# A change to a kernel

A Trainium2 kernel in raw Bass. Each change is traced through the code before it is run; then its result is given, and at the end why.

## The inputs

From the reference program:

~~~python
kernel_name = 'mk_seq_postln_d1_jaxref_r4_1a40e1'
_drawn_inputs = setup_inputs
def setup_inputs(seed: int=0):
    np.random.seed(seed)
    _w = jnp.asarray
    def _L0_attn_setup():
        import jax, jax.numpy as jnp
        import numpy as np
        import math
        B, N, E, D = (4, 2048, 256, 64)
        key = jax.random.key(seed)
        kx, kq, kk, kv, ko = jax.random.split(key, 5)
        x = jax.random.normal(kx, (B, N, E), dtype=jnp.float32)
        wq = jnp.sign(jax.random.normal(kq, (D, E), dtype=jnp.float32)) / math.sqrt(E)
        wk = jnp.sign(jax.random.normal(kk, (D, E), dtype=jnp.float32)) / math.sqrt(E)
        wv = jnp.sign(jax.random.normal(kv, (D, E), dtype=jnp.float32)) / math.sqrt(E)
        wo = jnp.sign(jax.random.normal(ko, (E, D), dtype=jnp.float32)) / math.sqrt(D)
        return {'x': x, 'wq': wq, 'wk': wk, 'wv': wv, 'wo': wo}
    _L0_attn_in = _L0_attn_setup()
    def _L0_ffn_setup():
        import jax, jax.numpy as jnp
        import numpy as np
        D_IN, D_HID = (256, 1024)
        def _ternary(key, shape):
            return jax.random.randint(key, shape, -1, 2).astype(jnp.float32)
        def _tlin(x, w, s):
            return jnp.einsum('bsi,oi->bso', x, w) * s
        key = jax.random.key(seed)
        ks = jax.random.split(key, 12)
        inv = lambda fan: 1.0 / np.sqrt(fan).astype(np.float32)
        return {'x': jax.random.normal(ks[0], (4, 512, D_IN), dtype=jnp.float32), 'w1_w': _ternary(ks[1], (D_HID, D_IN)), 'w1_s': jax.random.uniform(ks[2], (D_HID,), dtype=jnp.float32) * inv(D_IN), 'w2_w': _ternary(ks[3], (D_HID, D_IN)), 'w2_s': jax.random.uniform(ks[4], (D_HID,), dtype=jnp.float32) * inv(D_IN), 'h1_w': _ternary(ks[5], (D_HID, D_HID)), 'h1_s': jax.random.uniform(ks[6], (D_HID,), dtype=jnp.float32) * inv(D_HID), 'h2_w': _ternary(ks[7], (D_HID, D_HID)), 'h2_s': jax.random.uniform(ks[8], (D_HID,), dtype=jnp.float32) * inv(D_HID), 'w3_w': _ternary(ks[9], (D_IN, D_HID)), 'w3_s': jax.random.uniform(ks[10], (D_IN,), dtype=jnp.float32) * inv(D_HID)}
    _L0_ffn_in = _L0_ffn_setup()
    _d = {'L0_attn_x': _L0_attn_in['x'], 'L0_attn_wq': _L0_attn_in['wq'], 'L0_attn_wk': _L0_attn_in['wk'], 'L0_attn_wv': _L0_attn_in['wv'], 'L0_attn_wo': _L0_attn_in['wo'], 'L0_ffn_w1_w': _L0_ffn_in['w1_w'], 'L0_ffn_w1_s': _L0_ffn_in['w1_s'], 'L0_ffn_w2_w': _L0_ffn_in['w2_w'], 'L0_ffn_w2_s': _L0_ffn_in['w2_s'], 'L0_ffn_h1_w': _L0_ffn_in['h1_w'], 'L0_ffn_h1_s': _L0_ffn_in['h1_s'], 'L0_ffn_h2_w': _L0_ffn_in['h2_w'], 'L0_ffn_h2_s': _L0_ffn_in['h2_s'], 'L0_ffn_w3_w': _L0_ffn_in['w3_w'], 'L0_ffn_w3_s': _L0_ffn_in['w3_s']}
    _x0 = _d['L0_attn_x']
    _d['L0_attn_x'] = jax.random.normal(jax.random.fold_in(jax.random.key(seed), 1), (1, 4096, 256), dtype=_x0.dtype)
    del _x0
    return _d
def setup_inputs(seed=0):
    import zlib
    import numpy as np
    out = dict(_drawn_inputs(seed))
    spreads = {}
    factors = {'L0_ffn_w1_w': 8.0,
     'L0_ffn_w1_s': 8.0,
     'L0_ffn_w2_w': 8.0,
     'L0_ffn_w2_s': 8.0,
     'L0_ffn_h1_w': 8.0,
     'L0_ffn_h1_s': 8.0,
     'L0_ffn_h2_w': 8.0,
     'L0_ffn_h2_s': 8.0,
     'L0_ffn_w3_w': 8.0,
     'L0_ffn_w3_s': 8.0}
    for name, (base, spread) in spreads.items():
        noise = np.random.default_rng([zlib.crc32(name.encode()), seed]).standard_normal(out[name].shape)
        drawn = base * np.exp(spread * noise) if base else spread * noise
        out[name] = jnp.asarray(drawn.astype(out[name].dtype))
    for name, factor in factors.items():
        out[name] = (out[name] * factor).astype(out[name].dtype)
    return out
~~~

## The kernel

This version passes the check below. Parts that the changes do not touch are left out, as marked.

~~~python
import math
import concourse.bass as bass
from concourse import mybir
from contextlib import ExitStack
P = 128
TOK, E, D, HID = 4096, 256, 64, 1024
BLK = 512
NB = TOK // BLK
NP = NB // 2
TPB = BLK // P
EC = E // P
HC = HID // P
HALF = HID // 2
KH = HC // 2
# ... lines 15 to 18 left out
W1_AT, W2_AT = 0, EC * HID
NPROD = 7
USES = 18
SLOTS = 3
# ... lines 23 to 29 stand in the diff
    return sum(2 if kind == "sums" else 1 for kind, _ in BIT_ORDER[:upto])
WARM_START = 7
# ... lines 32 to 38 stand in the diff
def homes(p, l):
    a, b, c, d, e, f = quarters(p)
    return (a, b, c, d, e, f) if l == 0 else (f, e, b, a, c, d)
def slot_of(p, u):
# ... lines 43 to 49 left out
def build(nc, xT_in, xr_in, wkv_src, wq_in, wo_in, w1_in, w2_in, h1_in, h2_in, w3_src, sc_in, s3_in, out):
    f32, f32r, i32, u16 = mybir.dt.float32, mybir.dt.float32r, mybir.dt.int32, mybir.dt.uint16
    ALU, ACT, AX = mybir.AluOpType, mybir.ActivationFunctionType, mybir.AxisListType
    ctx = ExitStack()
    with ctx:
        def sem(name):
            return ctx.enter_context(nc.semaphore(name))
        width = {f32: 4, f32r: 4, i32: 4, mybir.dt.bfloat16: 2, mybir.dt.uint8: 1}
        first = -(-nc.sbuf_base // 32) * 32
        top = [first]
        def sb(name, shape, dt=f32):
            at = top[0]
            top[0] = at + -(-math.prod(shape[1:]) * width[dt] // 32) * 32
            assert top[0] <= nc.sbuf_usable_end
            return nc.alloc_sbuf_tensor_at(name, shape, dt, offset=at)
        def over(name, at, shape, dt=f32):
            return nc.alloc_sbuf_tensor_at(name, shape, dt, offset=at)
        w12 = sb("w12", [P, 2 * EC * HID], f32r)
        w3_at = top[0]
        w3 = sb("w3", [P, HC, E], f32r)
        ring = sb("ring", [P, SLOTS, KH, HALF], f32r)
        q_at = top[0]
        quarter = [sb(f"quarter{i}", [P, KH, BLK]) for i in range(6)]
        u_at = top[0]
        U = sb("U", [P, 2, KH, BLK])
        r_at = top[0]
        R = [sb(f"R{i}", [P, 2, KH, BLK], f32r) for i in range(SLOTS)]
        xr = sb("xr", [P, 4, TPB * E])
        x1T_at = top[0]
        x1T = [sb(f"x1T{i}", [P, 2, EC, BLK], f32r) for i in range(2)]
        qs_at = top[0]
        qs = [sb(f"qs{i}", [P, BLK], f32r) for i in range(2)]
        sg_at = top[0]
        sg = sb("sg", [P, 2, BLK])
        junk = sb("junk", [P, 2 * WCH], mybir.dt.uint8)
        T1s = sb("T1s", [2 * D, 2, E], f32r)
        s3b = sb("s3b", [P, E])
        sc = sb("sc", [P, 4, HC])
# ... lines 88 to 97 left out
        lowf = sb("lowf", [P, 4, BITS])
        fsum = sb("fsum", [1, FLAGS])
        flag = sb("flag", [1, FLAGS], i32)
# ... lines 101 to 106 left out
        wq = over("wq", q_at + 2 * 8192, [P, EC, 2 * D])
        wqr = over("wqr", q_at + 2 * 8192 + 1024, [P, EC, 2 * D], f32r)
        xT = [over(f"xT{f}", r_at + 4096 * f, [P, TPB * E]) for f in range(NB)]
        xhi = [over(f"xhi{i}", x1T_at + 4096 * i, [P, EC, BLK], f32r) for i in range(4)]
        xlo = [over(f"xlo{f}", r_at + 4096 * f, [P, TPB * E], f32r) for f in range(NB)]
        t2_at, c11_at = q_at + 4 * 8192, q_at + 5 * 8192
        unit_at = (t2_at, r_at + 2 * 16384, r_at + 2 * 16384 + 8192, u_at, u_at + 8192, w3_at, x1T_at, x1T_at + 8192)
        beside_at = (c11_at, c11_at + 2048, c11_at + 4096, c11_at + 6144, qs_at, qs_at + 2048, sg_at + 2048, sg_at)
        unit = [over(f"unit{i}", unit_at[i], [P, 4, HALF]) for i in range(NU)]
        beside = [over(f"beside{i}", beside_at[i], [P, HALF]) for i in range(NU)]
        scaled = U[:, 1, 2:4, :].rearrange("p a n -> p (a n)").rearrange("p (t e) -> p t e", e=E)
        ps = ctx.enter_context(nc.psum_tensor("ps", [P, 8, BLK], f32))
        A, B = 0, 4
        w12_dram = nc.dram_tensor("w12_dram", (P, 2 * EC * HID), f32, kind="Internal").ap()
        q_dram = nc.dram_tensor("q_dram", (P, NB - 4, BLK), f32, kind="Internal").ap()
        w3_dram = nc.dram_tensor("w3_dram", (P, HC * E), f32, kind="Internal").ap()
# ... lines 123 to 132 left out
        unit_in = [sem(f"unit_in{i}") for i in range(NU)]
        unit_out = [sem(f"unit_out{i}") for i in range(NU)]
# ... lines 135 to 137 left out
        combo_step, combos_made, bits_done = sem("combo_step"), sem("combos_made"), sem("bits_done")
        flagsum, fsum_done, flag_done = sem("flagsum"), sem("fsum_done"), sem("flag_done")
# ... lines 140 to 143 left out
        op_tile, op_ready, tr_ready = sem("op_tile"), sem("op_ready"), sem("tr_ready")
        trhi_done, trlo_done = sem("trhi_done"), sem("trlo_done")
        l1_tile, silu_done, h_made = sem("l1_tile"), sem("silu_done"), sem("h_made")
        t_done, hi_done, lo_done = sem("t_done"), sem("hi_done"), sem("lo_done")
        lo_tail, shift_half, shift_done = sem("lo_tail"), sem("shift_half"), sem("shift_done")
        prod, cp_done, add_done, gelu_done = sem("prod"), sem("cp_done"), sem("add_done"), sem("gelu_done")
# ... lines 150 to 176 left out
        def n_add(L, i, j):
            return 12 * L + 4 * i + j + 1
# ... lines 179 to 183 left out
        UNIT_STORED = 32
        def rows_bank(b):
            if b < NB - 2:
                return A + 2 * (b % 2)
            return B + 2 * (b % 2)
        def rows_of(b):
            at = rows_bank(b)
            return ps[:, at:at + 2, :].rearrange("p a n -> p (a n)").rearrange("p (t e) -> p t e", e=E)
        def tail_rows(q):
            return ps[:, (B + 2, B + 3, A, A + 1)[q], 0:E]
        def tiles_of(x):
            return x.rearrange("p (t c n) -> p c t n", c=EC, t=TPB)
# ... lines 196 to 203 stand in the diff
            sources = (h1_in, h2_in)
            def load_xT(f):
                sp.dma_start(xT[f][:, :], xT_in[:, f * TPB * E:(f + 1) * TPB * E]).then_inc(xT_here[f], 16)
            def store_q(b):
                sp.wait_ge(q_raw, b - 1)
                sp.dma_start(q_dram[:, b - 4, :], q_stage[b - 4][:, :]).then_inc(q_stored, 16)
            def load_q(b):
                sp.wait_ge(q_stored, 16 * (NB - 4))
                sp.dma_start(xr[:, b % 4, 0:BLK], q_dram[:, b - 4, :]).then_inc(xf_in[b % 4], 16)
            def load_rows(b):
                sp.dma_start(xr[:, b % 4, :], xr_in[:, b * TPB * E:(b + 1) * TPB * E]).then_inc(xf_in[b % 4], 16)
            def relay_w12(i):
                at = i * EC * HID
                sp.dma_start(w12_dram[:, at:at + EC * HID], (w1_in, w2_in)[i]).then_inc(w12_relayed[i], 16)
            def load_w12(i):
                at = i * EC * HID
                sp.wait_ge(w12_relayed[i], 16)
                sp.dma_start(w12[:, at:at + EC * HID].bitcast(f32), w12_dram[:, at:at + EC * HID]).then_inc(w12_in[i], 16)
            def relay_hidden(l):
                src = sources[l].rearrange("p (h i n) -> p h i n", h=2, i=KH)[:, :, :, 0:HALF]
                for h in range(2):
                    sp.dma_start(combos[:, l, 5 + h, :, :], src[:, h, :, :]).then_inc(hidden_relayed[l], 16)
            def load_unit(i):
                if i >= 6:
                    sp.wait_ge(l1_tile, 2 * HC * (i - 5))
                src = sources[i // KH].rearrange("p (h i n) -> p h i n", h=2, i=KH)[:, :, i % KH, :]
                sp.dma_start(unit[i][:, :, :].rearrange("p (h a) n -> p h (a n)", h=2), src).then_inc(unit_in[i], 16)
            def store_unit(i):
                sp.wait_ge(combos_made, i + 1)
                sp.dma_start(combos[:, i // KH, 0:4, i % KH, :], unit[i][:, :, :]).then_inc(unit_out[i], 16)
                sp.dma_start(combos[:, i // KH, 4, i % KH, :], beside[i][:, :]).then_inc(unit_out[i], 16)
            def load_ring(g):
                L, n = g // NPROD, g % NPROD
                if g >= SLOTS:
                    sp.wait_ge(prod, n_prod((g - SLOTS) // NPROD, (g - SLOTS) % NPROD, KH - 1))
                if L < 2 and n == 0:
                    sp.wait_ge(hidden_relayed[L], 32)
                if L < 2 and n == 2:
                    for i in range(L * KH, (L + 1) * KH):
                        sp.wait_ge(unit_out[i], UNIT_STORED)
                sp.dma_start(ring[:, g % SLOTS, :, :].bitcast(f32), combos[:, L % 2, combo_of[n], :, :]).then_inc(ring_in[g % SLOTS], 16)
            def store_block(b):
                if b == NB - 2:
                    sp.wait_ge(tail_norm, TPB)
                else:
                    sp.wait_ge(norm_done[1], b + 1)
                sp.dma_start(out[:, b * TPB * E:(b + 1) * TPB * E], xr[:, b % 4, :]).then_inc(stored[b % 2], 16)
            sp.dma_start(xT[0][:, 0:E], xT_in[:, 0:E]).then_inc(x_first, 16)
            sp.dma_start(xT[0][:, E:TPB * E], xT_in[:, E:TPB * E]).then_inc(xT_here[0], 16)
# ... lines 253 to 255 left out
            for dst, src in ((wo[:, :], wo_in), (sc[:, :, :], sc_in), (s3b[:, :], s3_in.partition_broadcast(P))):
                sp.dma_start(dst, src).then_inc(cst_in, 16)
# ... lines 258 to 284 left out
            sp.dma_start(w3_dram, w3_src).then_inc(w3_relayed, 16)
            for p in range(NP):
# ... lines 287 to 293 left out
                if p > 0:
                    store_block(2 * p - 1)
                    if p < NP - 1:
                        sp.wait_ge(stored[0], 16 * p)
                        load_q(2 * p + 2)
                load_ring(g + 5)
                if 0 < p < NP - 1:
                    sp.wait_ge(stored[1], 16 * p)
# ... lines 302 to 304 left out
                load_ring(g + 6)
                if p == 0:
                    store_unit(6)
                if p < NP - 1:
                    for b in (2 * p + 2, 2 * p + 3):
                        sp.wait_ge(qlo_done, b + 1)
                        load_rows(b)
                for n in range(7, 14 if p == NP - 1 else 17):
                    if p == 0 and n == 8:
                        store_unit(7)
                    load_ring(g + n)
                    if p == 0 and n == 9:
                        sp.wait_ge(w3_relayed, 16)
                        sp.wait_ge(unit_out[5], UNIT_STORED)
                        sp.wait_ge(bits_done, n_bits("sums", 5))
                        sp.dma_start(w3[:, :, :].rearrange("p k e -> p (k e)").bitcast(f32), w3_dram).then_inc(w3_in, 16)
            store_block(NB - 2)
            for q in range(TPB):
                sp.wait_ge(*((tile_norm[1], q + 1) if q < TPB - 1 else (last_norm[1], 1)))
                at = (NB - 1) * TPB * E + q * E
                sp.dma_start(out[:, at:at + E], xr[:, 3, q * E:(q + 1) * E]).then_inc(stored[1], 16)
            sp.wait_ge(stored[0], NP * 16)
            sp.wait_ge(stored[1], (NP - 1 + TPB) * 16)
        @block.gpsimd
        def _(pool):
# ... lines 330 to 337 left out
            nc.gpsimd.memset(lowf[:, :, :], 0.0).then_inc(made, 1)
            pool.wait_ge(made, 7)
            def combine(i):
                w11, w21, w12_, w22 = (unit[i][:, a, :] for a in range(4))
                pool.wait_ge(unit_in[i], 16)
                pool.wait_ge(bits_done, n_bits("whole", i))
                if i in (4, 5):
                    pool.wait_ge(op_ready, 1)
                if i >= 6:
                    pool.wait_ge(h_made, 2 * HC)
                nc.gpsimd.tensor_tensor(beside[i][:, :], w11, w21, ALU.subtract).then_inc(combo_step, 1)
                pool.wait_ge(combo_step, 3 * i + 1)
                nc.gpsimd.tensor_tensor(w21, w21, w22, ALU.add).then_inc(combo_step, 1)
                pool.wait_ge(combo_step, 3 * i + 2)
                nc.gpsimd.tensor_tensor(w11, w21, w11, ALU.subtract).then_inc(combo_step, 1)
                pool.wait_ge(combo_step, 3 * i + 3)
                nc.gpsimd.tensor_tensor(w12_, w12_, w11, ALU.subtract).then_inc(combos_made, 1)
# ... lines 355 to 384 left out
            def quarter_made(p, l, which, c):
                if l == 0:
                    pool.wait_ge(h_made, HC * (2 * p + which // 2) + KH * (which % 2) + c + 1)
                else:
                    pool.wait_ge(gelu_done, n_gelu(2 * p, (0, 1, 3, 2)[which], c))
            def differences(p, l):
                L = 2 * p + l
                x11, _, x12, x22, t2 = (quarter[i] for i in homes(p, l)[:5])
                for c in range(KH):
# ... lines 394 to 400 left out
                    elif p > 0:
                        pool.wait_ge(lo_done, n_split(p - 1, 16, c))
                    else:
                        pool.wait_ge(unit_out[0], UNIT_STORED)
                        pool.wait_ge(bits_done, n_bits("sums", 0))
# ... lines 406 to 416 left out
            combine(0)
            inverse_deviation_tilewise(0)
            combine(1)
            inverse_deviation(0, 1)
# ... lines 421 to 432 stand in the diff
                        combine(i)
                differences(p, 1)
                if p < NP - 1:
# ... lines 436 to 445 left out
        def _(act):
            taken = [0]
            def bits(src, s, col):
                if taken[0]:
                    act.wait_ge(bits_done, taken[0])
                taken[0] += 1
                n = math.prod(src.shape[1:])
                dst = junk[:, 0:n] if len(src.shape) == 2 else junk[:, 0:n].rearrange("p (a n) -> p a n", a=src.shape[1])
                nc.scalar.activation(dst, src, ACT.Copy, accum_out=lowf[:, s, col:col + 1]).then_inc(bits_done, 1)
            def bits_of_wq():
                bits(low_halves(wq[:, :, :].rearrange("p c n -> p (c n)")), 0, BITS - 1)
# ... lines 457 to 462 left out
                nc.scalar.copy(xhi[f % 4].rearrange("p c (t n) -> p c t n", t=TPB), tiles_of(xT[f])).then_inc(xhi_done, 1)
            def bits_of_w12(i):
                act.wait_ge(w12_in[i // EC], 16)
# ... lines 466 to 478 stand in the diff
            def raw_q(b):
                act.wait_ge(q_ready, b + 1)
                nc.scalar.copy(xr[:, b, 0:BLK] if b < 4 else q_stage[b - 4][:, :], ps[:, Q_BANK[b], :]).then_inc(q_raw, 1)
            def hi_of_q(b):
                if b < 2:
                    act.wait_ge(q_ready, b + 1)
                else:
                    act.wait_ge(op_ready, max(b - 2, 1))
                if b in (2, 3):
                    act.wait_ge(q_raw, b - 1)
                    act.wait_ge(unit_out[b + 2], UNIT_STORED)
                    act.wait_ge(bits_done, n_bits("sums", b + 2))
                elif b >= 4:
                    act.wait_ge(xf_in[b % 4], Q_HERE)
                nc.scalar.copy(qs[b % 2][:, :], ps[:, Q_BANK[b], :] if b < 2 else xr[:, b % 4, 0:BLK]).then_inc(qhi_done, 1)
            def hi_of_transposed(b, bank):
                act.wait_ge(tr_ready, b + 1)
                if b in (2, 3):
                    act.wait_ge(unit_out[b + 4], UNIT_STORED)
                for c in range(EC):
                    nc.scalar.copy(x1T[b % 2][:, 0, c, :], ps[:, bank + c, :]).then_inc(trhi_done, 1)
# ... lines 500 to 503 left out
            def silu(beta, j, base):
                act.wait_ge(l1_tile, 2 * HC * beta + 2 * j + 1)
                if beta > 0 or j >= 2:
                    act.wait_ge(h_made, HC * beta + j - 1)
                if beta == 2 and j == 0:
                    act.wait_ge(unit_out[6], UNIT_STORED)
                    act.wait_ge(unit_out[7], UNIT_STORED)
                nc.scalar.activation(sg[:, j % 2, :], ps[:, base + (2 * j) % 4, :], ACT.Silu, scale=sc[:, 0, j:j + 1]).then_inc(silu_done, 1)
            def slot_free(p, u):
# ... lines 513 to 516 left out
                if p < 0:
                    if u == USES - 1:
                        act.wait_ge(unit_out[1], UNIT_STORED)
                        act.wait_ge(unit_out[2], UNIT_STORED)
                elif u < 2 * NPROD:
                    act.wait_ge(prod, n_prod(2 * p + u // NPROD, u % NPROD, KH - 1))
                elif u < 16:
                    act.wait_ge(w3a, p + 1)
                elif u == 16:
# ... lines 526 to 528 left out
            def hi(p, u, c):
# ... lines 530 to 532 left out
                elif n in (2, 3, 4, 5):
                    act.wait_ge(t_done, n_t(L, t_of(n, c)))
                elif u < NPROD:
                    beta, at = {0: (2 * p, 0), 1: (2 * p, KH), 6: (2 * p + 1, KH)}[n]
                    act.wait_ge(h_made, HC * beta + at + c + 1)
# ... lines 538 to 541 left out
            def copy_out(L, i, j):
# ... lines 543 to 545 left out
                elif L > 0:
                    act.wait_ge(gelu_done, n_gelu(L - 1, 3 if i == 0 else 2, j))
                if i == 0 and L == 0:
                    act.wait_ge(unit_out[3], UNIT_STORED)
                if i == 2 and L == 0:
                    act.wait_ge(unit_out[4], UNIT_STORED)
                    act.wait_ge(bits_done, n_bits("sums", 4))
                if i == 2 and L % 2 == 0 and L > 0:
                    act.wait_ge(sum_done[1], L)
                nc.scalar.copy(U[:, 1 if i == 2 else 0, j, :], ps[:, B + j, :]).then_inc(cp_done, 1)
            def gelu(p, l, i, j):
# ... lines 557 to 559 left out
                if i == 0:
                    act.wait_ge(add_done, n_add(L, 0, j))
# ... lines 562 to 564 left out
                    elif p > 0:
                        act.wait_ge(lo_done, n_split(p - 1, 17, j))
                    else:
                        for i in range(KH):
                            act.wait_ge(unit_out[i], UNIT_STORED)
                elif i == 1:
                    act.wait_ge(prod, n_prod(L, 4, j))
                    src, dst = ps[:, B + j, :], t2
                    act.wait_ge(lo_done, n_split(p, u0 + 2, j))
                    act.wait_ge(t_done, n_t(L, 15))
                elif i == 2:
                    act.wait_ge(add_done, n_add(L, 1, j))
                    src, dst = U[:, 1, j, :], x11
                    act.wait_ge(lo_done, n_split(p, u0 + 3, j))
                else:
                    act.wait_ge(add_done, n_add(L, 2, j))
# ... lines 581 to 583 left out
            def hidden(p, l):
                L, u0 = 2 * p + l, NPROD * l
                more = p < NP - 1
                for j in range(KH):
                    copy_out(L, 0, j)
# ... lines 589 to 610 stand in the diff
                            hi_of_q(2 * p + 2 + i)
                        else:
                            hi_of_transposed(2 * p + 2 + i, A + 2 * i)
                for j in range(KH):
# ... lines 615 to 622 stand in the diff
                for j in range(KH):
                    gelu(p, l, 2, j)
                    hi(p, u0 + 7, j)
                if l == 1 and not more:
                    for c in range(KH):
# ... lines 628 to 633 stand in the diff
                        hi(p, u0 + 8, j)
                    elif not more:
                        hi(p, u0 + 10, j)
            nc.scalar.dma_start(wkv[:, :, :], wkv_src).then_inc(wkv_in, 16)
            nc.scalar.dma_start(wq[:, :, :], wq_in).then_inc(wq_here, 16)
# ... lines 639 to 642 left out
            nc.scalar.copy(wqr[:, :, :], wq[:, :, :]).then_inc(wq_rounded, 1)
# ... lines 644 to 653 left out
            bits_of_whole(0)
# ... lines 655 to 657 left out
            nc.scalar.activation(T1s[:, 0, :], ps[:, 3, 0:E], ACT.Copy, scale=CTX_SCALE).then_inc(t1_hi, 1)
# ... lines 659 to 664 left out
            bits_of_whole(1)
# ... lines 666 to 669 left out
            for j in range(HC):
                silu(0, j, A)
                if j == 0:
                    bits_of_whole(2)
                if j == 2:
                    bits_of_sums(0)
# ... lines 676 to 679 left out
                if j == 6:
                    bits_of_whole(3)
            for j in range(HC):
                silu(1, j, A)
                if j == 0:
# ... lines 685 to 695 stand in the diff
                if p < NP - 1:
                    beta = 2 * p + 2
                    for j in range(HC):
                        silu(beta, j, B)
                        hi(p, 15 + j // KH, j % KH)
                    for j in range(HC):
                        silu(beta + 1, j, B)
# ... lines 703 to 713 left out
        def _(dve):
            def flag_out(s):
                dve.wait_ge(flagsum, s + 1)
                nc.vector.tensor_reduce(fsum[:, s:s + 1], flag_at(s), AX.X, ALU.max).then_inc(fsum_done, 1)
                dve.wait_ge(fsum_done, s + 1)
                nc.vector.tensor_scalar(flag[:, s:s + 1], fsum[:, s:s + 1], 0.0, None, ALU.is_gt).then_inc(flag_done, 1)
            def lo_of_q(b):
                lower = slice(D, 2 * D)
                raw = ps[lower, Q_BANK[b], :] if b < 2 else xr[lower, b % 4, 0:BLK]
# ... lines 723 to 729 left out
            def lo_of_transposed(b, bank):
                for c in range(EC):
                    dve.wait_ge(trhi_done, b * EC + (c + 1))
                    nc.vector.tensor_tensor(x1T[b % 2][:, 1, c, :], ps[:, bank + c, :], x1T[b % 2][:, 0, c, :].bitcast(f32),
                                            ALU.subtract).then_inc(trlo_done, 1)
            def residual1(b, bank):
                dve.wait_ge(op_ready, b)
                dve.wait_ge(xf_in[b % 4], xf_rows(b))
                nc.vector.tensor_tensor(xr[:, b % 4, :], ps[:, bank:bank + 2, :].rearrange("p a n -> p (a n)"),
# ... lines 739 to 749 left out
            def stats(ln, b, n, tiles=range(TPB)):
# ... lines 751 to 754 left out
                elif b == 2:
# ... lines 756 to 773 left out
            def gate(p, beta, j, base):
                x11, x21, x12, x22 = homes(p, 0)[:4]
                dst = ((x11, x21), (x12, x22))[beta % 2][j // KH]
                dve.wait_ge(silu_done, HC * beta + j + 1)
                dve.wait_ge(l1_tile, 2 * HC * beta + 2 * j + 2)
                nc.vector.scalar_tensor_tensor(quarter[dst][:, j % KH, :], ps[:, base + (2 * j + 1) % 4, :], sc[:, 1, j:j + 1],
                                               sg[:, j % 2, :], ALU.mult, ALU.mult).then_inc(h_made, 1)
# ... lines 781 to 785 left out
            def add_first(L, j):
                dve.wait_ge(cp_done, n_copy(L, 0, j))
                dve.wait_ge(prod, n_prod(L, 1, j))
                nc.vector.tensor_tensor(U[:, 0, j, :], ps[:, A + j, :], U[:, 0, j, :], ALU.add).then_inc(add_done, 1)
            def add_fourth(L, j):
                dve.wait_ge(cp_done, n_copy(L, 2, j))
                dve.wait_ge(prod, n_prod(L, 5, j))
                nc.vector.tensor_tensor(U[:, 1, j, :], ps[:, A + j, :], U[:, 1, j, :], ALU.add).then_inc(add_done, 1)
            def add_third(L, j):
                dve.wait_ge(cp_done, n_copy(L, 1, j))
                dve.wait_ge(prod, n_prod(L, 6, j))
                nc.vector.tensor_tensor(U[:, 0, j, :], ps[:, A + j, :], U[:, 0, j, :], ALU.add).then_inc(add_done, 1)
            def hidden(p, l):
                L, u0 = 2 * p + l, NPROD * l
                more = p < NP - 1
                a, b = 2 * p + 2, 2 * p + 3
                if l == 0 and p > 0:
                    residual2(2 * p - 1)
# ... lines 804 to 809 stand in the diff
                    if j > 0:
                        lo(p, u0 + 3, j - 1)
                if l == 0 and p > 0:
# ... lines 813 to 821 left out
                if more:
                    for i in range(2):
                        if l == 0:
                            lo_of_q(a + i)
                        else:
                            lo_of_transposed(a + i, A + 2 * i)
                for j in range(KH):
                    lo(p, u0 + 6, j)
                for j in range(KH + 1):
                    if j < KH:
                        add_fourth(L, j)
                    if L == 0 and j == 1:
                        residual1(a, B)
                    if L == 0 and j == KH - 1:
                        residual1(b, B + 2)
                    if j > 0:
                        lo(p, u0 + 7, j - 1)
                if l == 0 and p > 0 and more:
# ... lines 840 to 848 stand in the diff
                if l == 1 and not more:
                    residual2(NB - 2)
                for j in range(KH + 1):
# ... lines 852 to 863 left out
            for f in range(NB):
# ... lines 865 to 867 left out
                nc.vector.tensor_copy(kv[f % 2][:, :], ps[:, f % 2, :]).then_inc(kv_out, 1)
                if f < NB - 1:
                    low_x(f)
                if f == 0:
                    flag_out(0)
# ... lines 873 to 875 left out
            nc.vector.tensor_copy(ET[:, :, :], ps[0:D, 2, 0:D].unsqueeze(1).broadcast_to([D, 2, D])).then_inc(et_out, 1)
# ... lines 877 to 879 left out
            nc.vector.scalar_tensor_tensor(T1s[:, 1, :], ps[:, 3, 0:E], CTX_SCALE, T1s[:, 0, :].bitcast(f32),
# ... lines 881 to 893 left out
            def attention_residual(q, y):
                dve.wait_ge(op_tile, q + 1)
                return nc.vector.tensor_tensor(y, ps[:, q, 0:E], y, ALU.add)
# ... lines 897 to 903 left out
            flag_out(1)
# ... lines 905 to 907 left out
            for j in range(HC):
                gate(0, 0, j, A)
# ... lines 910 to 917 left out
            for j in range(HC):
                if j == KH:
                    dve.wait_ge(q_stored, 16 * (NB - 4))
                gate(0, 1, j, A)
                if j == 0:
                    lo(0, 0, KH - 1)
                elif j <= KH:
                    lo(0, 1, j - 1)
                if j == 5:
                    flag_out(2)
            for p in range(NP):
                hidden(p, 0)
                hidden(p, 1)
                if p < NP - 1:
                    beta = 2 * p + 2
                    for j in range(HC):
                        gate(p + 1, beta, j, B)
# ... lines 935 to 938 left out
                    for j in range(HC):
                        gate(p + 1, beta + 1, j, B)
# ... lines 941 to 948 left out
        def _(pe):
            def q_pieces(pieces, view):
                for n in pieces:
# ... lines 952 to 959 left out
                    last = nc.tensor.matmul(ps[:, Q_BANK[b], :], wqr[:, c, :] if view is exact else wq[:, c, :], view(x),
# ... lines 961 to 963 left out
            def kv_products(f):
# ... lines 965 to 971 left out
                for q in range(TPB):
                    if f == 0 and q == 1:
                        pe.wait_ge(xT_here[0], 16)
                    for c in range(EC):
                        last = nc.tensor.matmul(ps[:, f % 2, q * P:(q + 1) * P], xt[:, q, c, :], wkv[:, c, :],
                                                start=c == 0, stop=c == EC - 1)
                last.then_inc(kv_ready, 1)
            def energy(f):
                pe.wait_ge(kv_out, f + 1)
                for q in range(TPB):
                    k, v = kv[f % 2][:, q * P:q * P + D], kv[f % 2][:, q * P + D:(q + 1) * P]
                    last = nc.tensor.matmul(ps[0:D, 2, 0:D], v, k, start=(f == 0 and q == 0),
                                            stop=(f == NB - 1 and q == TPB - 1))
                last.then_inc(et_ready, 1)
            def keep_clock(n, bank):
                for _ in range(n):
                    nc.tensor.matmul(ps[:, bank, :], zeros[:, 0:P], zeros[:, :], start=True, stop=True)
# ... lines 989 to 994 left out
            def attention_out(b, to):
# ... lines 996 to 998 left out
                last.then_inc(op_ready, 1)
            def transposed_tile(b, q, bank):
                y = xr[:, b % 4, :].rearrange("p (t e) -> p t e", e=E)
                for c in range(EC):
                    last = nc.tensor.transpose(ps[:, bank + c, q * P:(q + 1) * P], y[:, q, c * P:(c + 1) * P], ident[:, :])
                return last
            def transposes(b, bank):
                pe.wait_ge(norm_done[0], b)
                for q in range(TPB):
# ... lines 1008 to 1018 stand in the diff
            inexact = [None] * FLAGS
            def load_flag(s):
                pe.wait_ge(flag_done, s + 1)
# ... lines 1022 to 1026 left out
            def stages_from(s, stages):
                if s == len(stages):
                    return
                load_flag(s)
                with pe.If(inexact[s] == 0):
                    stages[s](exact)
                    stages_from(s + 1, stages)
                with pe.Else():
                    for n in range(s, len(stages)):
                        pe.wait_ge(flag_done, n + 1)
                        stages[n](plain)
            def l1_free(beta, t):
                p = beta // 2
                if t >= 4:
                    u = t - 4
                    pe.wait_ge(silu_done if u % 2 == 0 else h_made, HC * beta + u // 2 + 1)
                elif beta % 2 == 1:
                    pe.wait_ge(silu_done if t % 2 == 0 else h_made, HC * (beta - 1) + HC - 1 + t // 2)
                elif beta > 0:
                    pe.wait_ge(gelu_done, n_gelu(2 * p - 1, 1, t))
                elif t == 3:
                    pe.wait_ge(q_raw, NB - 2)
            def l1(beta, base, view, side=None):
                for t in range(2 * HC):
                    j, at = t // 2, (W1_AT, W2_AT)[t % 2]
# ... lines 1052 to 1054 left out
                    for n in range(2 * EC):
# ... lines 1056 to 1058 left out
                        w = view(w12[:, at + c * HID + j * P:at + c * HID + (j + 1) * P])
                        last = nc.tensor.matmul(ps[:, base + t % 4, :], w, view(x1T[beta % 2][:, part, c, :]),
# ... lines 1061 to 1064 left out
            def bank_free(p, l, n, j):
                L = 2 * p + l
                if n == 0 and l == 0:
# ... lines 1068 to 1070 left out
                    elif j == 0:
                        pe.wait_ge(h_made, 2 * HC * (p + 1))
                elif n == 0:
# ... lines 1074 to 1076 left out
                elif n == 1 and l == 0:
                    if j == 0:
                        if p == 0:
                            pe.wait_ge(h_made, 2 * HC)
                        else:
                            pe.wait_ge(w3_used, 2 * p)
                elif n == 1:
                    pe.wait_ge(add_done, n_add(L - 1, 2, j))
                elif n in (2, 3, 4):
                    pe.wait_ge(cp_done, n_copy(L, n - 2, j))
                elif n == 5:
                    pe.wait_ge(add_done, n_add(L, 0, j))
                    if p < NP - 1 and l == 1 and j == 0:
                        pe.wait_ge(trlo_done, EC * (2 * p + 4))
                else:
                    pe.wait_ge(add_done, n_add(L, 1, j))
            def product(p, l, n, view):
                L, u = 2 * p + l, NPROD * l + n
# ... lines 1095 to 1103 stand in the diff
                    for k in range(KH):
                        if j == 0:
                            pe.wait_ge(lo_done, n_split(p, u, k))
                        w = view(ring[:, g % SLOTS, k, j * P:(j + 1) * P])
                        for part in range(2):
                            last = nc.tensor.matmul(ps[:, bank + j, :], w, view(R[slot_of(p, u)][:, part, k, :]),
                                                    start=n in (0, 1, 5) and k == 0 and part == 0,
# ... lines 1111 to 1121 stand in the diff
                        transposes(a + i, A + 2 * i)
                product(p, l, 4, view)
                product(p, l, 5, view)
                if l == 0 and more:
                    for i in range(2):
                        pe.wait_ge(gelu_done, n_gelu(L, 1, 2 * i + 1))
# ... lines 1128 to 1134 stand in the diff
                product(p, l, 6, view)
            def w3_half(b, half, view):
                p, u = b // 2, 14 + 2 * (b % 2) + half
                at = {14: 0, 15: KH, 16: KH, 17: 0}[u]
                first = u in (14, 16)
                slot = R[slot_of(p, u)]
                if first and b < NB - 2:
                    for j in range(2 * (b % 2), 2 * (b % 2) + 2):
                        pe.wait_ge(add_done, n_add(2 * p + 1, 2, j))
                elif first:
                    for j in range(2 * (b % 2), 2 * (b % 2) + 2):
                        pe.wait_ge(gelu_done, n_gelu(2 * p + 1, 1, j))
                for k in range(KH):
                    pe.wait_ge(lo_done, n_split(p, u, k))
                    w = view(w3[:, at + k, :])
# ... lines 1150 to 1160 left out
            def w3_last(view):
                p, L = NP - 1, 2 * NP - 1
                def tile(u, q):
                    first = u == 16
                    slot, at = R[slot_of(p, u)], KH if first else 0
                    if first:
                        pe.wait_ge(*((gelu_done, n_gelu(L, 1, 2 + q)) if q < 2 else (add_done, n_add(L, 2, q - 2))))
                    for k in range(KH):
                        if q == 0:
                            pe.wait_ge(*((lo_tail, k + 1) if first else (lo_done, n_split(p, 16, k))))
                        for part in range(2):
                            last = nc.tensor.matmul(tail_rows(q), view(slot[:, part, k, q * P:(q + 1) * P]), view(w3[:, at + k, :]),
# ... lines 1173 to 1183 left out
            flag_sum(0)
            kv_products(1)
            energy(0)
            def front(view):
# ... lines 1188 to 1198 left out
                pe.wait_ge(fsum_done, 1)
                nc.tensor.matmul(ps[:, 3, 0:E], ET[:, :, :].rearrange("p a d -> p (a d)"), wo[:, :],
# ... lines 1201 to 1203 left out
                for q in range(TPB):
                    attention_tile(0, q, ps[:, q, 0:E]).then_inc(op_tile, 1)
# ... lines 1206 to 1212 left out
                flag_sum(1)
# ... lines 1214 to 1216 left out
                attention_half(1).then_inc(op_ready, 1)
# ... lines 1218 to 1220 left out
            def attention_half(h):
                pe.wait_ge(qlo_done, 2)
                pe.wait_ge(q_raw, 4 + h)
                for q in (2 * h, 2 * h + 1):
                    last = attention_tile(1, q, ps[:, 4 + h, q % 2 * E:(q % 2 + 1) * E])
                return last
            def first_l1(view):
# ... lines 1228 to 1231 left out
                def flag_side(t):
                    if t == HC + 4:
                        pe.wait_ge(trlo_done, 2 * EC)
# ... lines 1235 to 1241 stand in the diff
                    if p > 0:
                        hidden(p, 0, view)
                        hidden(p, 1, view)
                    if p < NP - 1:
                        l1(2 * p + 2, B, view)
# ... lines 1247 to 1249 left out
                        l1(2 * p + 3, B, view)
# ... lines 1251 to 1253 left out
            with pe.If(inexact[FLAGS - 1] == 0):
# ... lines 1255 to 1257 left out
def kernel(**inputs):
# ... lines 1259 to 1264 left out
    arrays = {
# ... lines 1266 to 1272 left out
        "h1T": get("ffn_h1_w").T.reshape(HC, P, HID).transpose(1, 0, 2).reshape(P, HC * HID),
        "h2T": get("ffn_h2_w").T.reshape(HC, P, HID).transpose(1, 0, 2).reshape(P, HC * HID),
        "w3T": get("ffn_w3_w").T.reshape(HC, P, E).transpose(1, 0, 2).reshape(P, HC * E),
        "scales": np.stack([get("ffn_" + n).reshape(HC, P) for n in ("w1_s", "w2_s", "h1_s", "h2_s")]).transpose(2, 0, 1),
# ... lines 1277 to 1285 left out
~~~

## The check

Each version is built for the chip and then run in the instruction-level simulator with its race detector on. The run must end, and the outputs must be finite and agree with the reference within bounds. A version can fail by a data race, a semaphore race, a deadlock, NaN or inf, wrong values, a read of memory that it has not written, or a refusal by the build. The simulator fills memory that was never written with NaN and refuses most reads of bytes that still belong to an earlier tile.

## Change 1, to the kernel above

~~~diff
--- before.py
+++ after.py
@@ -23,7 +23,7 @@
 NU = 2 * KH
 BITS = 3 * KH
 BIT_ORDER = [("wq", 0), ("whole", 0), *[("w12", i) for i in range(4)], ("whole", 1), ("whole", 2), ("sums", 0), ("whole", 3),
-             ("sums", 1), ("sums", 2), ("sums", 3), ("whole", 4), ("whole", 5), ("sums", 4),
+             ("sums", 1), ("whole", 4), ("sums", 2), ("sums", 3), ("whole", 5), ("sums", 4),
              ("whole", 6), ("whole", 7), ("sums", 5), ("sums", 6), ("sums", 7), ("w3", 0), ("w3", 1)]
 def n_bits(what, i):
     upto = BIT_ORDER.index((what, i)) + 1
@@ -32,7 +32,7 @@
 TR1_AFTER = 4
 ACT_TILES = (2, 3)
 Q_BETWEEN = 4
-FLAGS = 5
+FLAGS = 7
 Q_BANK = (4, 5, 6, 7, 5, 4, 5, 3)
 def quarters(p):
     return (0, 1, 2, 3, 4, 5) if p % 2 == 0 else (1, 0, 3, 2, 5, 4)
@@ -196,8 +196,8 @@
         def low_halves(ap):
             return ap.bitcast(u16).rearrange("p (n two) -> p n two", two=2)[:, :, 0]
         def flag_at(s):
-            bank = (A + 3, A, B + 3, B + 3, B)[s]
-            return ps[0:1, bank, 0:(1, BITS, BITS, BITS, 4 * BITS)[s]]
+            bank = (A + 3, A, B + 3, A + 3, B + 3, A + 3, B)[s]
+            return ps[0:1, bank, 0:(1, 4, KH, 2 * KH, KH, 2 * KH, 4 * BITS)[s]]
         block = ctx.enter_context(nc.Block())
         @block.sync
         def _(sp):
@@ -421,12 +421,11 @@
             pool.wait_ge(norm_done[0], 1)
             combine(2)
             combine(3)
+            combine(4)
             for p in range(NP):
                 differences(p, 0)
                 if p > 0:
                     inverse_deviation(1, 2 * p)
-                else:
-                    combine(KH)
                 further_differences(p, 0)
                 if p == 0:
                     for i in range(KH + 1, NU):
@@ -466,13 +465,13 @@
                 bits(low_halves(w12[:, i * WCH:(i + 1) * WCH]), 0, i)
             def bits_of_whole(i):
                 act.wait_ge(unit_in[i], 16)
-                bits(unit[i][:, 0:3:2, :].bitcast(u16).rearrange("p a (n two) -> p a n two", two=2)[:, :, :, 0], 1 + i // KH, 3 * (i % KH))
+                bits(unit[i][:, 0:3:2, :].bitcast(u16).rearrange("p a (n two) -> p a n two", two=2)[:, :, :, 0], 1 + i // KH, i % KH)
             def bits_of_sums(i, parts=range(2)):
                 act.wait_ge(combos_made, i + 1)
                 if 0 in parts:
-                    bits(low_halves(unit[i][:, :, :].rearrange("p a n -> p (a n)")), 1 + i // KH, 3 * (i % KH) + 1)
+                    bits(low_halves(unit[i][:, :, :].rearrange("p a n -> p (a n)")), 1 + i // KH, KH + 2 * (i % KH))
                 if 1 in parts:
-                    bits(low_halves(beside[i][:, :]), 1 + i // KH, 3 * (i % KH) + 2)
+                    bits(low_halves(beside[i][:, :]), 1 + i // KH, KH + 2 * (i % KH) + 1)
             def bits_of_w3(h):
                 act.wait_ge(w3_in, 16)
                 bits(low_halves(w3[:, h * KH:(h + 1) * KH, :].rearrange("p k e -> p (k e)")), 3, h)
@@ -589,22 +588,23 @@
                     hi(p, u0 + 2, j)
                 if L == 0:
                     bits_of_whole(5)
+                if L == 1:
+                    bits_of_sums(7)
                 for j in range(KH):
                     gelu(p, l, 0, j)
                     hi(p, u0 + 3, j)
-                if L == 0:
-                    bits_of_sums(4)
-                    bits_of_whole(6)
                 for j in range(KH):
                     copy_out(L, 1, j)
                     hi(p, u0 + 4, j)
+                    if L == 0 and 1 <= j <= 2:
+                        bits_of_sums(4, range(j - 1, j))
                 if L == 0:
-                    bits_of_whole(7)
+                    bits_of_whole(6)
                 for j in range(KH):
                     copy_out(L, 2, j)
                     hi(p, u0 + 5, j)
                 if L == 0:
-                    bits_of_sums(5)
+                    bits_of_whole(7)
                 if more:
                     for i in range(2):
                         if l == 0:
@@ -615,8 +615,7 @@
                     gelu(p, l, 1, j)
                     hi(p, u0 + 6, j)
                 if L == 0:
-                    bits_of_sums(6)
-                    bits_of_sums(7)
+                    bits_of_sums(5)
                 if L == 1:
                     for h in range(2):
                         bits_of_w3(h)
@@ -628,6 +627,8 @@
                         hi(p, u0 + 8, c)
                     for c in range(KH):
                         hi(p, u0 + 9, c)
+                if L == 0:
+                    bits_of_sums(6)
                 for j in range(KH):
                     gelu(p, l, 3, j)
                     if l == 0:
@@ -685,11 +686,11 @@
                     bits_of_sums(1)
                 if j < KH:
                     hi(0, 1, j)
-                if j == 3:
+                if j == 1:
+                    bits_of_whole(4)
+                if j == 4:
                     bits_of_sums(2)
-                if j == 5:
-                    bits_of_sums(3)
-            bits_of_whole(4)
+            bits_of_sums(3)
             for p in range(NP):
                 hidden(p, 0)
                 hidden(p, 1)
@@ -804,6 +805,10 @@
                     stats(1, 2 * p - 1, 2 * p)
                 for j in range(KH):
                     lo(p, u0 + 2, j)
+                    if L == 0 and j == 1:
+                        flag_out(3)
+                    if L == 1 and j == KH - 1:
+                        flag_out(5)
                 for j in range(KH + 1):
                     if j < KH:
                         add_first(L, j)
@@ -840,9 +845,9 @@
                     residual1(a, B)
                     residual1(b, B + 2)
                 if L == 0:
-                    flag_out(3)
+                    flag_out(4)
                 if p == 0 and l == 1:
-                    flag_out(4)
+                    flag_out(6)
                 if l == 1 and not more:
                     for c in range(KH):
                         lo(p, u0 + 8, c)
@@ -1008,11 +1013,11 @@
                     last = transposed_tile(b, q, bank)
                 last.then_inc(tr_ready, 1)
             def flag_sum(s):
-                pe.wait_ge(bits_done, (n_bits("wq", 0), n_bits("w12", 3), n_bits("sums", KH - 1), n_bits("sums", NU - 1), n_bits("w3", 1))[s])
-                if s == 0:
-                    at = lowf[:, 0, BITS - 1:BITS]
-                elif s < FLAGS - 1:
-                    at = lowf[:, s - 1, :]
+                pe.wait_ge(bits_done, n_bits(*(("wq", 0), ("w12", 3), ("whole", KH - 1), ("sums", KH - 1), ("whole", NU - 1),
+                                               ("sums", NU - 1), ("w3", 1))[s]))
+                if s < FLAGS - 1:
+                    row, col, n = ((0, BITS - 1, 1), (0, 0, 4), (1, 0, KH), (1, KH, 2 * KH), (2, 0, KH), (2, KH, 2 * KH))[s]
+                    at = lowf[:, row, col:col + n]
                 else:
                     at = lowf[:, :, :].rearrange("p s c -> p (s c)")
                 nc.tensor.matmul(flag_at(s), ones[:, :], at, start=True, stop=True).then_inc(flagsum, 1)
@@ -1095,9 +1100,17 @@
                 g = NPROD * L + n
                 bank = B if n in (0, 2, 3, 4) else A
                 for j in range(KH):
+                    if L == 0 and n == 0 and j == KH - 1:
+                        pe.wait_ge(h_made, 2 * HC)
+                        flag_sum(3)
                     if L == 0 and n == 6 and j == KH - 1:
                         pe.wait_ge(sum_done[0], 3)
-                        flag_sum(3)
+                        flag_sum(4)
+                    if L == 1 and n == 1 and j == 0:
+                        pe.wait_ge(add_done, n_add(0, 2, KH - 1))
+                        flag_sum(5)
+                    if L < 2 and n == 1 and j == KH - 1:
+                        pe.wait_ge(fsum_done, 4 + 2 * L)
                     bank_free(p, l, n, j)
                     if j == 0:
                         pe.wait_ge(ring_in[g % SLOTS], 16 * (g // SLOTS + 1))
@@ -1111,11 +1124,17 @@
                                                     stop=n in (1, 4, 6) and k == KH - 1 and part == 1, skip_group_check=True)
                     last.then_inc(prod, 1)
             def hidden(p, l, view):
+                without_sums(p, l, view)
+                with_sums(p, l, view)
+            def without_sums(p, l, view):
+                product(p, l, 0, view)
+                product(p, l, 1, view)
+            def with_sums(p, l, view):
                 L = 2 * p + l
                 more = p < NP - 1
                 a, b = 2 * p + 2, 2 * p + 3
-                for n in range(4):
-                    product(p, l, n, view)
+                product(p, l, 2, view)
+                product(p, l, 3, view)
                 if more and l == 1:
                     for i in range(2):
                         pe.wait_ge(add_done, n_add(L, 0, 2 * i + 1))
@@ -1128,7 +1147,7 @@
                         attention_out(a + i, lambda q, at=B + 2 * i: ps[:, at + q // 2, q % 2 * E:(q % 2 + 1) * E])
                 if p == 0 and l == 1:
                     pe.wait_ge(gelu_done, n_gelu(L, 1, 0))
-                    flag_sum(4)
+                    flag_sum(6)
                 if not more and l == 1:
                     w3_half(NB - 2, 0, view)
                     w3_half(NB - 2, 1, view)
@@ -1235,7 +1254,8 @@
                         flag_sum(2)
                 l1(0, A, view, side)
                 l1(1, A, view, flag_side)
-            stages_from(0, (front, first_l1, lambda view: hidden(0, 0, view), lambda view: hidden(0, 1, view)))
+            stages_from(0, (front, first_l1, lambda view: without_sums(0, 0, view), lambda view: with_sums(0, 0, view),
+                            lambda view: without_sums(0, 1, view), lambda view: with_sums(0, 1, view)))
             load_flag(FLAGS - 1)
             def rest(view):
                 for p in range(NP):
~~~

### Trace

**Step 1. The hunks in order.**
- BIT_ORDER: `whole 4` moves up to sit after `sums 1`. The tail `whole 6, whole 7, sums 5, sums 6, sums 7, w3` is unchanged. `n_bits` counts on semaphore `bits_done` shift.
- `FLAGS` goes 5 to 7. `fsum` and `flag` grow by two words.
- `flag_at`: banks (3, 0, 7, 3, 7, 3, 4), widths (1, 4, 4, 8, 4, 8, 48).
- Pool: `combine(4)` moves before `differences(0, 0)`.
- `bits_of_whole` and `bits_of_sums`: new columns of `lowf`.
- ACT `hidden`: sums 4 is split over the `copy_out(L, 1, j)` loop, whole 6 comes after it, whole 7 after `copy_out(L, 2, j)`, sums 5 after the `gelu 1` loop, sums 6 after `gelu 2`, sums 7 in L = 1.
- ACT silu(1) loop: whole 4 at j = 1, sums 2 at j = 4, sums 3 after the loop.
- DVE: `flag_out(3)` and `(5)` in the `lo(p, u0+2, j)` loop, then 4 and 6 later.
- PE: `flag_sum` table, new flag sums in `product`, a wait on `fsum_done`, `hidden` split in two, six stages.

**Step 2. Counts of `bits_done`.** "sums" counts 2, all else 1. Cumulative: wq 1, whole0 2, w12 3 to 6, whole1 7, whole2 8, sums0 10, whole3 11, sums1 13, whole4 14, sums2 16, sums3 18, whole5 19, sums4 21, whole6 22, whole7 23, sums5 25, sums6 27, sums7 29, w3 30 and 31. The ACT program order is: silu(0) with whole2, sums0, whole3; silu(1) with sums1 (j=0), whole4 (j=1), sums2 (j=4); sums3; then whole5, sums4 in two parts, whole6, whole7, sums5, sums6; in L=1 sums7 and w3. The order agrees with the table.

**Step 3. Columns of `lowf`.** Row 1 or 2: whole at 0..3, sums at 4 + 2(i%4) and the next, so 4..11. BITS is 12, so it fits. Row 0 has w12 at 0..3 and wq at 11. `flag_sum` slices (0,11,1), (0,0,4), (1,0,4), (1,4,8), (2,0,4), (2,4,8) match the `flag_at` widths. While flag 2 reads row 1 columns 0..3, ACT writes only columns 4 and up. Closed.

**Step 4. Bank 3 for flag 3.** PE at L=0, n=0, j=3 runs `pe.wait_ge(h_made, 2 * HC)`, 16, so the last l1 gate has read bank 3. Product 0 writes banks 4..7. DVE reduces bank 3 in `flag_out(3)`, and product 1 at j=3 waits `fsum_done` 4 before writing bank 3. For L=1, `flag_sum(5)` waits `n_add(0, 2, KH-1)` and product 1 j=3 waits `fsum_done` 6. Both are ordered.

**Step 5. Does each stage find its flag?** Flag 3 is summed in stage 2, flag 4 in stage 3 (n=6), flag 5 in stage 4. Products 0 and 1 use `combos[5 + h]`, the first output half of both halves, which are unit rows 0 and 2, the rows that `bits_of_whole` reads. The split by stage is sound in values.

**Step 6. `combine(4)` earlier.** It waits `unit_in[4]`, count 14 and `op_ready` 1. Count 14 comes at silu(1, 1), which needs l1 tiles and nothing from `differences(0, 0)`. Where SP issues `load_unit(4)` is left out, so its place cannot be checked.

**Step 7. Sums 3 next to `copy_out(0, 0, 0)`.** unit[3] lies on U[:, 0]. Part 1 of sums 3 waits for the count that part 0 made, so the read of unit[3] has finished before U[:, 0] is written. Closed by `act.wait_ge(bits_done, taken[0])`.

**Step 8. Readers of the "sums" counts that ACT itself waits on.** The sums moved later, so each ACT wait has to lie after the increments.
- `copy_out` with i=2, L=0 waits sums 4, count 21. Sums 4 part 0 runs at j=1 and part 1 at j=2 of the previous loop. Met.
- `hi_of_q(b)`, b in (2, 3), runs
  `act.wait_ge(bits_done, n_bits("sums", b + 2))`.
  For b=2: sums 4, 21. Met.
  For b=3: sums 5, count 25.

Where is `hi_of_q(3)` called? In `hidden(0, 0)`: `if more: for i in range(2): if l == 0: ... hi_of_q(2 * p + 2 + i)`, which gives b=2 and then b=3. The lines before it are now
`if L == 0: bits_of_whole(7)`,
where the old code had `bits_of_sums(5)`. The new `bits_of_sums(5)` follows the `gelu(p, l, 1, j)` loop, which comes after `hi_of_q`.

**Step 9. Following b=3.** When ACT reaches the wait, `taken[0]` is 23. `bits_done` is incremented only in `bits`, by ACT activations; no printed line on another engine increments it. The wait asks for 25. The two missing increments are `bits_of_sums(5)` parts 0 and 1, which stand behind this wait in ACT's own stream. ACT therefore stops for ever. Old version: 19 at whole 5, whole 6 and 7 before sums 5, all before `hi_of_q`, so it was met.

Is there a way past it? `unit_out[5]` is a separate semaphore and does not help. The wait sits outside any PE branch, and p=0, l=0 is traversed on every run.

**Step 10. Does anything fail sooner?** Reaching that point needs products 0 to 3, flag 3 and `combine(4)`, which steps 4 to 7 let through. `beside[5]` lies on qs[1], which `hi_of_q(3)` would overwrite before sums 5 reads it, but the wait prevents that write. After the stall, `qlo_done` 4 never comes, SP stops at `load_rows(3)`, and PE stops waiting for `bits_done` or lo parts.

The other moved waits: SP's w3 load waits sums 5 (25) only after `load_ring(9)`, which would have been fine; `hi_of_transposed` in L=1 follows sums 6 and 7 in program order.

**Step 11. Forecast.** The self-wait of ACT at `hi_of_q(3)`, 25 asked against 23 possible, is certain on every schedule and comes before any wrong value could reach an output. The unseen place of `load_unit(4)` could only add another stall. The version is expected to deadlock.

Verdict before the run: it deadlocks (chance of passing: 2 in 100).

### Result

The version deadlocked.

~~~text
DeadlockException: Deadlock detected!
simulate(): machine quiescent with 12 timeline(s) still parked — deadlock:
  Core 0: ACT waits for an instruction of its own.
  The program has branches, so an instruction said to be still to come may never run.
  Core 0: ACT is stuck at I-1275 (TensorCopy, kernel.py:492): bits_done (Sem152) is 23 and must be >= 25. ACT I-1306 (Activation, kernel.py:453) would add 1, but comes 18 instructions after this wait, on the same engine; 7 more instructions would add to it.
  Core 0: SP is stuck at I-223 (DMACopy, kernel.py:214): qlo_done (Sem165) is 3 and must be >= 4. DVE I-3191 (TensorTensor, kernel.py:725) would add 1, but DVE is stuck at it; 4 more instructions would add to it.
  Core 0: PL is stuck at I-546 (TensorTensor, kernel.py:396): gelu_done (Sem183) is 4 and must be >= 13. ACT I-1279 (Activation, kernel.py:582) would add 1, but comes 2
~~~

## Trying a fix

Step 9 found this fault: ACT's wait in `hi_of_q(3)` has `bits_done` 23 and needs 25, which only `bits_of_sums(5)`, later in ACT's own stream, supplies. SP's `qlo_done` 3 follows. Both parts of sums 5 must precede the `hi_of_q` loop.

~~~diff
--- before.py
+++ after.py
@@ -606,4 +606,5 @@
                 if L == 0:
                     bits_of_whole(7)
+                    bits_of_sums(5)
                 if more:
                     for i in range(2):
@@ -615,6 +616,4 @@
                     gelu(p, l, 1, j)
                     hi(p, u0 + 6, j)
-                if L == 0:
-                    bits_of_sums(5)
                 if L == 1:
                     for h in range(2):
~~~

The two increments bring `bits_done` to 25 before `hi_of_q(3)`, and `beside[5]` is read before `qs[1]` is overwritten. `BIT_ORDER` still matches. `combine(5)` needs count 19 and nothing from the `hi_of_q` loop, so no new cycle appears. Flag 4 reads columns 0 to 3 of row 2, which sums 5 does not write. The risk is a second fault hidden behind the stall, chiefly around flag 5 in L = 1, where the printed waits appear to close. Chance of passing: 87 in 100.

The patched version passed the check.

The run confirms the repaired order, in the simulator only; it was not run on a chip. The patch cures the fault, and the wait in `hi_of_q` still guards `qs[1]`. It gives up the later place of sums 5. "must precede the `hi_of_q` loop" is too strong: the call for b = 2 asks for 21, so sums 5 could also stand between the two calls, a place that no run tried.

## Why change 1 failed

The code decides the case: an in-order stream cannot pass a wait whose missing increments it issues later itself. Before the change, `bits_of_sums(5)` stood ahead of both `hi_of_q` calls, so the same wait was met when ACT reached it. A chip would hang too (not run): the Trainium skill's hang page lists unsatisfiable semaphore waits as a cause.

The trace in hindsight. The forecast was right, by the true cause. Steps 8 and 9 decided it, and recounted they hold. So does SP's stop at `load_rows(3)` in step 10. One side remark in step 10 is false: "PE stops waiting for `bits_done` or lo parts" is wrong about `bits_done`. PE's next wait on it is in `flag_sum(4)`, inside product 6, and before product 6 stands `pe.wait_ge(gelu_done, n_gelu(L, 1, 2 * i + 1))`, whose gelu comes after ACT's stop. The printed message does not reach PE, and the lines that would settle the lo parts are left out. Step 6 left the place of `load_unit(4)` open; ACT got past `bits_of_whole(4)`, so that load and whole 4 caused no stall. Step 5 rests on `combo_of`, which is left out. The pass of the patched version bears out that no second fault that the check finds lay behind the stall.

To carry over. When work that increments a semaphore is moved later in an engine's stream, list every wait on that count in the same stream, helpers with a computed index included, and check for each index that the wait can be met without the increments that now stand behind it. Here b = 2 passed and only b = 3 hung.
